# A change to a kernel

A Trainium2 kernel in raw Bass. Each change is traced through the code before it is run; then its result is given, and at the end why.

## The inputs

From the reference program:

~~~python
kernel_name = 'mk_adj_resnorm_d2_adj_512_e12ae5'
~~~

The reference program's inputs, by name, type and shape:

~~~text
x: float32 [4096, 512]
adj: float32 [4096, 4096]
L0_gnn_weight: float32 [512, 512]
L0_gnn_weight_u: float32 [4, 128, 1]
L0_gnn_weight_v: float32 [4, 128, 1]
L0_gnn_bias: float32 [1, 512]
L0_gnn_proj_w: float32 [512, 512]
L0_gnn_proj_b: float32 [512]
L1_gnn_weight: float32 [512, 512]
L1_gnn_bias: float32 [512]
L1_gnn_node_w: float32 [512, 1]
L1_gnn_edge_w: float32 [512, 512]
~~~

## The kernel

This version passes the check below. Parts that the changes do not touch are left out, as marked.

~~~python
import numpy as np
import concourse.bass as bass
from concourse import mybir
from contextlib import ExitStack
FP32 = mybir.dt.float32
F16 = mybir.dt.float16
BF16 = mybir.dt.bfloat16
U32 = mybir.dt.uint32
ALU = mybir.AluOpType
ACT = mybir.ActivationFunctionType
AX = mybir.AxisListType
RMAX = bass.bass_isa.ReduceOp.max
RADD = bass.bass_isa.ReduceOp.add
P = 128
N = 4096
D = 512
H = 4
DH = D // H
NT = N // P
KT = D // P
IC = 512
NIC = N // IC
IT = IC // P
# ... lines 24 to 30 left out
BIG = 3.0e38
X1S = 1024.0
PSCALE = 8.317766166719343
class Map:
    def __init__(self, nc, at):
        self.nc, self.at = nc, at
    def __call__(self, name, shape, dt, width):
        size = int(np.prod(shape[1:])) * width
        t = self.nc.alloc_sbuf_tensor_at(name, shape, dt, offset=self.at)
        self.at += (size + 31) // 32 * 32
        return t
def build(nc, x, adj, w0, wu, wv, b0, pw, pb, w1, b1, nw, ew, out):
    ctx = ExitStack()
    with ctx:
        def sem(name):
# ... lines 46 to 51 stand in the diff
        k.ident = keep("ident", [P, P], FP32, 4)
        k.f12 = keep("f12", [P, 2 * H, NT], FP32, 4)
        k.expo = keep("expo", [P, 4, H, NT], FP32, 4)
        k.qm = keep("qm", [P, 2, H, NT], FP32, 4)
        k.score = keep("score", [P, NT], FP32, 4)
        k.small = keep("small", [P, 32], FP32, 4)
        k.at = keep.at
        k.bank = [ctx.enter_context(nc.psum_tensor(f"bank{i}", [P, 512], FP32)) for i in range(8)]
        project0(nc, sem, k, x, w0, wu, wv, b0, pw, pb, w1, ew, y0_dram)
# ... lines 61 to 67 stand in the diff
    eng.wait_ge(done, value)
    eng.sem_inc(passed, 1)
def flat(ap):
    return ap.rearrange("p a n -> p (a n)")
X_BYTES = H * NT * 2 * 2 * XP * 2
def project0(nc, sem, k, x, w0, wu, wv, b0, pw, pb, w1, ew, y0_dram):
    k.sup = nc.alloc_sbuf_tensor_at("sup", [P, NT, D], FP32, offset=k.at + (X_BYTES + 31) // 32 * 32)
    m = Map(nc, k.at)
    w_sb = m("w_sb", [P, KT, D], FP32, 4)
    p_sb = m("p_sb", [P, KT, D], FP32, 4)
    u_bc = m("u_bc", [P, 2, D], FP32, 4)
    bias = m("bias", [P, 2, D], FP32, 4)
    x_in = m("x_in", [P, 4, D], FP32, 4)
# ... lines 81 to 87 left out
    ident, bank = k.ident, k.bank
    l1_in, l1_peak, l1_max, l1_step = sem("p0_l1_in"), sem("p0_l1_peak"), sem("p0_l1_max"), sem("p0_l1_step")
    k.s_e, k.s_w = k.small[:, 16:17], k.small[:, 17:18]
    k.inv_e2, k.inv_w = k.small[:, 18:19], k.small[:, 19:20]
    w_in, c_in, id_done, bias_done = sem("p0_w_in"), sem("p0_c_in"), sem("p0_id_done"), sem("p0_bias_done")
    x_loaded = [sem(f"p0_x_loaded{i}") for i in range(4)]
    y_stored = [sem(f"p0_y_stored{i}") for i in range(4)]
    passed = [sem(f"p0_passed{i}") for i in range(3)]
    xb_done, xT_ps, xT_done, mm_s, mm_y = (sem("p0_" + n) for n in ("xb_done", "xT_ps", "xT_done", "mm_s", "mm_y"))
    s_done, y_done, prod_done, f_done = (sem("p0_" + n) for n in ("s_done", "y_done", "prod_done", "f_done"))
    x_t = x.rearrange("(t p) d -> p t d", p=P)
    y_t = y0_dram.rearrange("(t p) d -> p t d", p=P)
    with nc.Block() as block:
        @block.sync
        def _(sp):
            sp.dma_start(w_sb[:], w0.rearrange("(k p) d -> p k d", p=P)).then_inc(w_in, 16)
            sp.dma_start(p_sb[:], pw.rearrange("(k p) d -> p k d", p=P)).then_inc(w_in, 16)
            for u in range(4):
                sp.dma_start(x_in[:, u, :], x_t[:, u, :]).then_inc(x_loaded[u], 16)
            sp.dma_start(u_bc[:, 0, :], wu.rearrange("h d o -> (h d o)").partition_broadcast(P)).then_inc(c_in, 16)
            sp.dma_start(u_bc[:, 1, :], wv.rearrange("h d o -> (h d o)").partition_broadcast(P)).then_inc(c_in, 16)
            sp.dma_start(bias[:, 0, :], b0.rearrange("a d -> (a d)").partition_broadcast(P)).then_inc(c_in, 16)
            sp.dma_start(bias[:, 1, :], pb.partition_broadcast(P)).then_inc(c_in, 16)
# ... lines 111 to 113 left out
            with sp.Fori(1, NT // 4) as q:
                for u in range(4):
                    wait_apart(sp, y_done, q * 4 + u + 1, passed[0])
                    sp.dma_start(y_t[:, bass.ds(q * 4 + (u - 4), 1), :], y_sb[:, u:u + 1, :]).then_inc(y_stored[u], 16)
                    sp.dma_start(x_in[:, u:u + 1, :], x_t[:, bass.ds(q * 4 + u, 1), :]).then_inc(x_loaded[u], 16)
# ... lines 119 to 124 left out
        def _(pool):
            nc.gpsimd.memset(ident[:], 0.0).then_inc(id_done, 1)
            pool.wait_ge(id_done, 1)
            nc.gpsimd.affine_select(out=ident[:], in_=ident[:], compare_op=ALU.not_equal, fill=1.0, base=0,
                                    pattern=[[-1, P]], channel_multiplier=1).then_inc(id_done, 1)
            pool.wait_ge(c_in, 64)
            nc.gpsimd.tensor_tensor(out=bias[:, 0, :], in0=bias[:, 0, :], in1=bias[:, 1, :],
                                    op=ALU.add).then_inc(bias_done, 1)
            pool.wait_ge(bias_done, 1)
            with pool.Fori(0, NT // 4) as q:
                for u in range(4):
                    pool.wait_ge(x_loaded[u], q * 16 + 16)
                    pool.wait_ge(y_done, q * 4 + u + 1)
                    nc.gpsimd.tensor_tensor(out=xb[:, u, :], in0=x_in[:, u, :], in1=bias[:, 0, :],
                                            op=ALU.add).then_inc(xb_done, 1)
            pool.wait_ge(l1_peak, 2)
            nc.gpsimd.partition_all_reduce(gmax, peak, P, RMAX).then_inc(l1_max, 1)
        def transpose_tile(pe, q, u):
            pe.wait_ge(x_loaded[u], q * 16 + 16)
            pe.wait_ge(xT_done, q * 4 + u + 1)
            for j in range(KT):
                last = nc.tensor.transpose(bank[u % 2][:, j * P:(j + 1) * P], x_in[:, u, j * P:(j + 1) * P], ident[:])
            last.then_inc(xT_ps, 1)
        def project_tile(pe, q, u):
            pe.wait_ge(xT_done, q * 4 + u + 3)
            pe.wait_ge(s_done, q * 4 + u + 1)
            for j in range(KT):
                last = nc.tensor.matmul(bank[2 + u % 2][:], xT[:, u % 2, j, :], w_sb[:, j, :],
                                        start=(j == 0), stop=(j == KT - 1))
            last.then_inc(mm_s, 1)
            pe.wait_ge(y_done, q * 4 + u + 3)
            for j in range(KT):
                last = nc.tensor.matmul(bank[4 + u % 2][:], xT[:, u % 2, j, :], p_sb[:, j, :],
                                        start=(j == 0), stop=(j == KT - 1))
            last.then_inc(mm_y, 1)
        @block.tensor
        def _(pe):
# ... lines 162 to 164 left out
            with pe.Fori(0, NT // 4 - 1) as q:
# ... lines 166 to 173 left out
        def _(act):
            act.sem_inc(xT_done, 2)
            act.sem_inc(s_done, 2)
            act.sem_inc(mm_y, 2)
            def copy_xT(q, u):
                act.wait_ge(xT_ps, q * 4 + u + 1)
                act.wait_ge(mm_y, q * 4 + u + 1)
                nc.scalar.activation(xT[:, u % 2, :, :].rearrange("p k n -> p (k n)"), bank[u % 2][:],
                                     ACT.Copy).then_inc(xT_done, 1)
            def copy_s(q, u):
                act.wait_ge(mm_s, q * 4 + u + 1)
                nc.scalar.activation(flat(k.sup[:, bass.ds(q * 4 + u, 1), :]), bank[2 + u % 2][:],
                                     ACT.Copy).then_inc(s_done, 1)
            copy_xT(0, 0)
            with act.Fori(0, NT // 4 - 1) as q:
# ... lines 189 to 196 left out
        def _(dve):
            dve.sem_inc(y_done, 4)
            dve.wait_ge(c_in, 64)
            def tile(q, u, first):
                t = q * 4 + u
                dve.wait_ge(s_done, t + 3)
                st = flat(k.sup[:, bass.ds(t, 1), :]) if not isinstance(t, int) else k.sup[:, t, :]
                for i in range(2):
                    last = nc.vector.tensor_tensor(
                        out=prod[:, u % 2, i * H:(i + 1) * H, :].rearrange("p h d -> p (h d)"), in0=st,
                        in1=u_bc[:, i, :], op=ALU.mult)
                last.then_inc(prod_done, 1)
                nc.vector.tensor_reduce(out=smax[:, bass.ds(t, 1)], in_=st, axis=AX.X, op=ALU.max,
                                        apply_absolute_value=True).then_inc(f_done, 1)
                dve.wait_ge(prod_done, t + 1)
                nc.vector.tensor_reduce(out=k.f12[:, :, bass.ds(t, 1)], in_=prod[:, u % 2, :, :], axis=AX.X,
                                        op=ALU.add).then_inc(f_done, 1)
                dve.wait_ge(mm_y, t + 3)
                dve.wait_ge(xb_done, t + 1)
                if not first:
                    dve.wait_ge(y_stored[u], q * 16)
                nc.vector.tensor_tensor(out=y_sb[:, u, :], in0=bank[4 + u % 2][:], in1=xb[:, u, :],
                                        op=ALU.add).then_inc(y_done, 1)
            for u in range(4):
                tile(0, u, True)
            with dve.Fori(1, NT // 4) as q:
# ... lines 223 to 232 left out
            link(lambda v: v.tensor_scalar(k.inv_e2, k.inv_e2, k.inv_e2, None, ALU.mult))
# ... lines 234 to 236 left out
def power_of_two(link, out, peak, room):
    link(lambda v: v.tensor_scalar(out, peak, 1e-30, None, ALU.max))
    link(lambda v: v.reciprocal(out, out))
    link(lambda v: v.tensor_scalar(out, out, room, None, ALU.mult))
    link(lambda v: v.tensor_scalar(out.bitcast(U32), out.bitcast(U32), 0x7F800000, None, ALU.bitwise_and))
def linker(nc, dve, done):
    count = [0]
    def link(step):
        step(nc.vector).then_inc(done, 1)
# ... lines 246 to 248 left out
def scale_support(nc, sem, k, f2_dram):
# ... lines 250 to 255 left out
    small, bank, ident, f12 = k.small, k.bank, k.ident, k.f12
    peak, gmax, scale, ratio = small[:, 0:5], small[:, 5:10], small[:, 10:11], small[:, 11:12]
    steps, g_out, e_done, f2_ps, f2_sb, f2_out = (sem("p1_" + n) for n in
                                                  ("steps", "g_out", "e_done", "f2_ps", "f2_sb", "f2_out"))
    local_done, arg_done, cs_done, t1_dve, t1_pool, hi_done, lo_done, den_done = (sem("p1_" + n) for n in (
# ... lines 261 to 267 left out
    with nc.Block() as block:
        @block.tensor
        def _(pe):
            nc.tensor.transpose(bank[0][:, 0:P], f12[:, H:2 * H, :].rearrange("p h t -> p (h t)"),
                                ident[:]).then_inc(f2_ps, 1)
        @block.sync
        def _(sp):
# ... lines 275 to 278 left out
        def _(pool):
# ... lines 280 to 289 left out
        def _(act):
            act.wait_ge(f2_ps, 1)
            nc.scalar.activation(f2r, bank[0][:, 0:P], ACT.Copy).then_inc(f2_sb, 1)
# ... lines 293 to 299 left out
            with act.Fori(0, NT // 2) as i:
                for u in range(2):
                    t = i * 2 + u
                    for mm, ready in ((0, t1_dve), (1, t1_pool)):
                        act.wait_ge(ready, t + 1)
                        nc.scalar.activation(half(t, mm, 0), t1[:, u, mm, :].rearrange("p (h d) -> p h d", h=H),
                                             ACT.Copy).then_inc(hi_done, 1)
        @block.vector
        def _(dve):
            link = linker(nc, dve, steps)
            link(lambda v: v.tensor_reduce(out=peak[:, 0:4], in_=f12[:, 0:H, :], axis=AX.X, op=ALU.max))
            dve.sem_inc(local_done, 1)
            dve.sem_inc(lo_done, 4)
# ... lines 313 to 318 left out
            dve.sem_inc(arg_done, 1)
# ... lines 320 to 334 left out
            dve.sem_inc(arg_done, 1)
# ... lines 336 to 342 left out
            dve.sem_inc(cs_done, 1)
            def scaled(t, u):
                dve.wait_ge(lo_done, t * 2 + 1)
                nc.vector.tensor_tensor(out=t1[:, u, 0, :].rearrange("p (h d) -> p h d", h=H), in0=sup(t),
                                        in1=fac(0, t), op=ALU.mult).then_inc(t1_dve, 1)
            def low(t, u):
                for mm in range(2):
                    dve.wait_ge(hi_done, t * 2 + mm + 1)
                    nc.vector.tensor_tensor(out=half(t, mm, 1), in0=t1[:, u, mm, :].rearrange("p (h d) -> p h d", h=H),
                                            in1=half(t, mm, 0), op=ALU.subtract).then_inc(lo_done, 1)
# ... lines 353 to 360 left out
def attend0(nc, sem, k, adj, y0_dram, f2_dram, x1_dram):
# ... lines 362 to 376 left out
    bank, ident, xs = k.bank, k.ident, k.xs
# ... lines 378 to 385 left out
    s = {n: sem("a0_" + n) for n in names}
    passed = [sem(f"a0_passed{i}") for i in range(3)]
    stage_in = [sem(f"a0_stage_in{i}") for i in range(2)]
    f2_in = [sem(f"a0_f2_in{h}") for h in range(2)]
    SIGN0, EDGE0, MASK0, FREE0, APS0, AT0, PART0, Y0 = 17, 2, 3, 4, 3, 1, 4, 1
    adj_r = adj.rearrange("(c i p) n -> p c i n", i=IT, p=P)
    y0_r = y0_dram.rearrange("(c i p) d -> p c i d", i=IT, p=P)
    x1_r = x1_dram.rearrange("(c i p) d -> p c i d", i=IT, p=P)
    f2_r = f2_dram.rearrange("(h c i) p -> h c (i p)", h=H, i=IT)
    with nc.Block() as block:
        @block.sync
        def _(sp):
            def load_quad(c, q):
                for u in range(2):
                    wait_apart(sp, s["aT_ps"], (c * NP + q * 2 + u) * 2 - 2 + APS0, passed[0])
# ... lines 401 to 406 left out
            def load_f2(c, h):
                wait_apart(sp, s["sign_done"], (c * H + h - 1) * NP + SIGN0, passed[0])
# ... lines 409 to 441 left out
        def transpose_pair(pe, c, q, u):
            pe.wait_ge(stage_in[u], (c * (NP // 2) + q) * 16 + 16)
            quad = c * NQ + q
            for j in range(2):
# ... lines 446 to 449 left out
                for i in range(IT):
                    last = nc.tensor.transpose(bank[6 + j][:, i * P:(i + 1) * P],
# ... lines 452 to 454 left out
        def _(pe):
# ... lines 456 to 488 left out
        def _(act):
# ... lines 490 to 497 left out
            def signs(c, h, q, tr=None, tr_q=None):
                for u in range(2):
                    act.wait_ge(s["edge_done"], (c * H + h) * NP + q * 2 + u - 1 + EDGE0)
                    for j in range(2):
                        last = nc.scalar.activation(sign[:, u, j, :], f2b[:, h % 2, :], ACT.Sign,
                                                    bias=k.f12[:, h, bass.ds(q * 4 + 2 * u + j, 1)])
# ... lines 504 to 506 left out
            def read_out(c, h, br):
# ... lines 508 to 511 left out
                for i in range(IT):
                    last = nc.scalar.activation((part, part2)[br][:, i, :], slot(h % 2, br * IT + i), ACT.Copy,
                                                scale=k.expo[:, 2 + br, h, bass.ds(c * IT + i, 1)])
                last.then_inc(s["part_done"], 1)
            def deviation(c):
                act.wait_ge(s["mv_done"], c * 2 + 2)
                nc.scalar.activation(rstd[:], mv[:, :, 1], ACT.Sqrt).then_inc(s["std_done"], 1)
            def normalize(c):
                act.wait_ge(s["inv_done"], c * 2 + 2)
                for i in range(IT):
                    last = nc.scalar.activation(y[:, i, :], y[:, i, :], ACT.Identity, bias=mv[:, i, 0:1],
                                                scale=rstd[:, i:i + 1])
                last.then_inc(s["y_final"], 1)
# ... lines 525 to 555 left out
        def _(dve):
            dve.sem_inc(s["edge_done"], EDGE0)
            dve.sem_inc(s["aT_last"], AT0)
            dve.sem_inc(s["mask_done"], MASK0)
            dve.sem_inc(s["mask_free"], FREE0)
            def edges(c, h, q, u):
# ... lines 562 to 568 left out
                nc.vector.tensor_tensor(out=signed[:, u, :, :].rearrange("p j n -> p (j n)"),
                                        in0=sign[:, u, :, :].rearrange("p j n -> p (j n)"),
                                        in1=aT[:, bass.ds(q * 4 + 2 * u, 2), :].rearrange("p j n -> p (j n)"),
                                        op=ALU.mult).then_inc(s["edge_done"], 1)
            def branches(c, h, q, u, j):
                t4 = 2 * u + j
                dve.wait_ge(s["mask_free"], (c * H + h) * NT + q * 4 + t4 - 3 + FREE0)
                for br, op in ((0, ALU.max), (1, ALU.min)):
                    last = nc.vector.tensor_scalar(mask[:, t4, br, :], signed[:, u, j, :], 0.0,
                                                   k.qm[:, br, h, bass.ds(q * 4 + t4, 1)], op, ALU.mult)
                last.then_inc(s["mask_done"], 1)
            def copy_last(c, q):
                dve.wait_ge(s["edge_done"], edges_before(c, q))
                dve.wait_ge(s["aT_ps"], c * NT + q * 4 + 4 + APS0)
                nc.vector.tensor_copy(flat(aT[:, bass.ds(q * 4 + 3, 1), :]), bank[7][:]).then_inc(s["aT_last"], 1)
# ... lines 584 to 609 left out
            def variance(c):
                wait_apart(dve, s["stat_done"], c * IT + IT, passed[1])
                for i in range(IT):
                    last = nc.vector.bn_aggr(mv[:, i, :], stats[:, i, :])
                last.then_inc(s["mv_done"], 1)
                dve.wait_ge(s["mv_done"], c * 2 + 1)
                nc.vector.tensor_scalar(mv[:, :, 1], mv[:, :, 1], EPS, None, ALU.add).then_inc(s["mv_done"], 1)
# ... lines 617 to 619 left out
            def shift_of(c):
                dve.wait_ge(s["inv_done"], c * 2 + 1)
                nc.vector.scalar_tensor_tensor(out=mv[:, :, 0], in0=mv[:, :, 0], scalar=-1.0, in1=rstd[:],
                                               op0=ALU.mult, op1=ALU.mult).then_inc(s["inv_done"], 1)
# ... lines 624 to 653 left out
            with dve.Fori(0, NQ) as q:
                dve.wait_ge(s["aT_ps"], q * 4 + 4 + APS0)
                nc.vector.tensor_copy(flat(aT[:, bass.ds(q * 4 + 3, 1), :]), bank[7][:]).then_inc(s["aT_last"], 1)
# ... lines 657 to 668 left out
        def _(pool):
            pool.sem_inc(s["y_added"], Y0)
            def add_head(c, h):
                hh = c * H + h
                pool.wait_ge(s["part_done"], hh * 2 + 2 + PART0)
                nc.gpsimd.tensor_tensor(out=part[:], in0=part[:], in1=part2[:], op=ALU.add).then_inc(s["sum_done"], 1)
# ... lines 675 to 683 left out
                nc.gpsimd.tensor_tensor(out=ys, in0=ys, in1=part[:, :, 0:DH], op=ALU.add).then_inc(s["y_added"], 1)
            with pool.Fori(0, NIC) as c:
                for h in range(H):
                    add_head(c, h)
def project1(nc, sem, k, w1, nw, ew, x1_dram):
    m = Map(nc, k.at)
    k.hT = m("hT", [P, 2, KT, N], F16, 2)
# ... lines 691 to 694 left out
    x_in = m("x1_in", [P, 2, IT, D], FP32, 4)
    xT = m("x1T", [P, 2, 2, KT, IC], F16, 2)
    n_bc = m("n_bc", [P, D], FP32, 4)
    prod = m("prod1", [P, IT, D], FP32, 4)
    assert m.at <= nc.sbuf_usable_end, m.at
    bank, ident, small = k.bank, k.ident, k.small
    PASSES = ((0, 0), (0, 1), (1, 0))
    steps, n_in, w_high, w_low, xT_ps, xT_high, xT_low, mm, hi, lo, prod_done, score_done, node_max, \
        node_exp, node_sum = (sem("p2_" + n) for n in (
            "steps", "n_in", "w_high", "w_low", "xT_ps", "xT_high", "xT_low", "mm", "hi", "lo",
            "prod_done", "score_done", "node_max", "node_exp", "node_sum"))
    w_in = [sem(f"p2_w_in{i}") for i in range(2)]
    passed = [sem(f"p2_passed{i}") for i in range(3)]
    x_loaded = [sem(f"p2_x_loaded{i}") for i in range(2)]
    x1_r = x1_dram.rearrange("(c i p) d -> p c i d", i=IT, p=P)
    NJ = KT + IT
    with nc.Block() as block:
        @block.sync
        def _(sp):
            def load_x(c2, u):
                wait_apart(sp, score_done, c2 * 2 + u + 1, passed[0])
                wait_apart(sp, xT_low, (c2 * 2 + u) * KT - 2 * KT + 2 + 2 * KT, passed[0])
                sp.dma_start(x_in[:, u, :, :], x1_r[:, bass.ds(c2 * 2 + u, 1), :, :].rearrange(
# ... lines 718 to 724 left out
            with sp.Fori(1, NIC // 2) as c2:
# ... lines 726 to 728 left out
        def _(pool):
# ... lines 730 to 734 left out
        def _(pe):
            def transposes(c2, u):
                c = c2 * 2 + u
                pe.wait_ge(x_loaded[u], c2 * 16 + 16)
                for j in range(KT):
                    pe.wait_ge(xT_low, c * KT + j + 1)
                    for i in range(IT):
                        last = nc.tensor.transpose(bank[j % 2][:, i * P:(i + 1) * P],
                                                   x_in[:, u, i, j * P:(j + 1) * P], ident[:])
                    last.then_inc(xT_ps, 1)
            def product(c2, u, j):
# ... lines 746 to 748 left out
                for a, b in PASSES:
                    for i in range(KT):
# ... lines 751 to 756 left out
                        last = nc.tensor.matmul(bank[2 + j % 4][:], left, right, start=(n == 0), stop=(n == 11))
                        n += 1
                last.then_inc(mm, 1)
            def chunk(c2, u, following, first=False):
                pe.wait_ge(xT_low, (c2 * 2 + u) * KT + KT + 2)
                for j in range(NJ):
                    if first and j % KT == 0:
# ... lines 764 to 768 left out
            chunk(0, 0, (0, 1), first=True)
            with pe.Fori(0, NIC // 2 - 1) as c2:
# ... lines 771 to 773 left out
        def place(c2, u, j, part):
            c = c2 * 2 + u
            if j < KT:
                return k.hT[:, part, j, bass.ds(c * IC, IC)]
            return flat(k.v[:, part, bass.ds(c * IT + (j - KT), 1), :])
        @block.scalar
        def _(act):
            def high_x(c2, u):
                c = c2 * 2 + u
                for j in range(KT):
                    act.wait_ge(xT_ps, c * KT + j + 1)
                    nc.scalar.activation(xT[:, u, 0, j, :], bank[j % 2][:], ACT.Copy, scale=X1S
                                         ).then_inc(xT_high, 1)
            def high(c2, u, following, first=False):
                for j in range(NJ):
                    act.wait_ge(mm, (c2 * 2 + u) * NJ + j + 1)
                    nc.scalar.activation(place(c2, u, j, 0), bank[2 + j % 4][:], ACT.Copy, scale=1.0 / X1S
                                         ).then_inc(hi, 1)
                    if j == 3 and following is not None:
                        high_x(*following)
            high_x(0, 0)
            for i, scale in enumerate((k.s_e, k.s_w)):
                act.wait_ge(w_in[i], 16)
                nc.scalar.activation(w_parts[:, i, 0, :], w_sb[:, i, :], ACT.Copy, scale=scale
                                     ).then_inc(w_high, 1)
            high(0, 0, (0, 1))
            with act.Fori(0, NIC // 2 - 1) as c2:
                high(c2, 1, (c2 + 1, 0))
                high(c2 + 1, 0, (c2 + 1, 1))
            high(NIC // 2 - 1, 1, None)
            act.wait_ge(node_max, 3)
            nc.scalar.activation(k.score[:], k.score[:], ACT.Exp, bias=small[:, 22:23],
                                 accum_out=small[:, 23:24]).then_inc(node_exp, 2)
        @block.vector
        def _(dve):
            dve.sem_inc(lo, 4)
            dve.sem_inc(score_done, 2)
            dve.sem_inc(xT_low, 2)
            link = linker(nc, dve, steps)
            def low_x(c2, u):
                c = c2 * 2 + u
                for j in range(KT):
                    dve.wait_ge(xT_high, c * KT + j + 1)
                    nc.vector.scalar_tensor_tensor(out=xT[:, u, 1, j, :], in0=bank[j % 2][:], scalar=X1S,
                                                   in1=xT[:, u, 0, j, :], op0=ALU.mult, op1=ALU.subtract
                                                   ).then_inc(xT_low, 1)
            def chunk(c2, u, following):
                c = c2 * 2 + u
                dve.wait_ge(x_loaded[u], c2 * 16 + 16)
                for i in range(IT):
                    last = nc.vector.tensor_tensor(out=prod[:, i, :], in0=x_in[:, u, i, :], in1=n_bc[:], op=ALU.mult)
                last.then_inc(prod_done, 1)
                for j in range(NJ):
                    dve.wait_ge(hi, c * NJ + j + 1)
                    nc.vector.scalar_tensor_tensor(out=place(c2, u, j, 1), in0=bank[2 + j % 4][:],
                                                   scalar=1.0 / X1S, in1=place(c2, u, j, 0),
                                                   op0=ALU.mult, op1=ALU.subtract).then_inc(lo, 1)
                    if j == 1:
                        dve.wait_ge(prod_done, c + 1)
                        nc.vector.tensor_reduce(out=k.score[:, bass.ds(c * IT, IT)], in_=prod[:], axis=AX.X,
                                                op=ALU.add).then_inc(score_done, 1)
# ... lines 835 to 837 left out
            for i, scale in enumerate((k.s_e, k.s_w)):
                dve.wait_ge(w_high, i + 1)
                nc.vector.scalar_tensor_tensor(out=w_parts[:, i, 1, :], in0=w_sb[:, i, :], scalar=scale,
                                               in1=w_parts[:, i, 0, :], op0=ALU.mult, op1=ALU.subtract
                                               ).then_inc(w_low, 1)
            dve.wait_ge(n_in, 16)
            chunk(0, 0, (0, 1))
            with dve.Fori(0, NIC // 2 - 1) as c2:
                chunk(c2, 1, (c2 + 1, 0))
                chunk(c2 + 1, 0, (c2 + 1, 1))
            chunk(NIC // 2 - 1, 1, None)
            dve.wait_ge(score_done, NIC + 2)
            link(lambda v: v.tensor_reduce(out=small[:, 20:21], in_=k.score[:], axis=AX.X, op=ALU.max))
            dve.sem_inc(node_max, 1)
            dve.wait_ge(node_max, 2)
            link(lambda v: v.tensor_scalar(small[:, 22:23], small[:, 21:22], -1.0, None, ALU.mult))
            dve.sem_inc(node_max, 1)
# ... lines 855 to 867 stand in the diff
    st = m("st1", [P, 2, 16], FP32, 4)
# ... lines 869 to 935 stand in the diff
                for j in range(4):
                    last = nc.tensor.transpose(bank[4 + g % 2][:, j * P:(j + 1) * P],
                                               pr[:, u, (g * 4 + j) * P:(g * 4 + j + 1) * P], ident[:])
                last.then_inc(s["pT_ps"], 1)
            def values(t, u, g):
                pe.wait_ge(s["lo"], t * NC + g + 3)
                if g == 0:
                    pe.wait_ge(s["sum_done"], t + 1)
                for j in range(4):
                    for a, b in ((0, 0), (0, 1), (1, 0)):
                        last = nc.tensor.matmul(bank[6 + u][:], pT[:, g % 2, a, j * P:(j + 1) * P],
# ... lines 947 to 978 stand in the diff
                nc.scalar.activation(pT[:, g % 2, 0, :], bank[4 + g % 2][:], ACT.Copy).then_inc(s["hi"], 1)
# ... lines 980 to 997 stand in the diff
            dve.sem_inc(s["s_done"], S0)
# ... lines 999 to 1010 stand in the diff
                dve.wait_ge(s["s_done"], t * NC + NC + S0)
                nc.vector.tensor_reduce(out=st[:, u, 0:1], in_=cmax[:, u, :], axis=AX.X, op=ALU.max
                                        ).then_inc(s["max_done"], 1)
                dve.wait_ge(s["max_done"], t * 3 + 1)
                nc.vector.tensor_scalar(st[:, u, 3:4], st[:, u, 0:1], k.inv_e2, -1.0, ALU.mult, ALU.mult
                                        ).then_inc(s["max_done"], 1)
                dve.wait_ge(s["max_done"], t * 3 + 2)
                nc.vector.tensor_scalar(st[:, u, 1:2], st[:, u, 3:4], PSCALE, None, ALU.add
                                        ).then_inc(s["bias_done"], 1)
                nc.vector.tensor_scalar(st[:, u, 4:5], st[:, u, 0:1], -1.0e38, k.score[:, bass.ds(t, 1)],
                                        ALU.is_gt, ALU.mult).then_inc(s["max_done"], 1)
            def low(t, u, g):
                dve.wait_ge(s["hi"], t * NC + g + 1)
                nc.vector.tensor_tensor(out=pT[:, g % 2, 1, :], in0=bank[4 + g % 2][:], in1=pT[:, g % 2, 0, :],
                                        op=ALU.subtract).then_inc(s["lo"], 1)
            def coef(t, u):
                dve.wait_ge(s["exp_done"], t + 1)
                dve.wait_ge(s["max_done"], t * 3 + 3)
                nc.vector.reciprocal(st[:, u, 5:6], st[:, u, 2:3]).then_inc(s["coef_done"], 1)
                dve.wait_ge(s["coef_done"], t * 2 + 1)
                nc.vector.tensor_scalar(st[:, u, 5:6], st[:, u, 5:6], st[:, u, 4:5], None, ALU.mult
                                        ).then_inc(s["coef_done"], 1)
            def total(t, u):
                dve.wait_ge(s["pv"], t * NC + NC + 2)
                dve.wait_ge(s["coef_done"], t * 2 + 2)
                dve.wait_ge(s["x_biased"], t + 1)
                nc.vector.scalar_tensor_tensor(out=xr[:, u, :], in0=bank[6 + u][:], scalar=st[:, u, 5:6],
                                               in1=xr[:, u, :], op0=ALU.mult, op1=ALU.add).then_inc(s["sum_done"], 1)
                dve.wait_ge(s["sum_done"], t + 3)
                nc.vector.bn_stats(st[:, u, 6:12], xr[:, u, :]).then_inc(s["stat_done"], 1)
                wait_apart(dve, s["stat_done"], t + 1, passed[2])
                nc.vector.bn_aggr(st[:, u, 14:16], st[:, u, 6:12]).then_inc(s["mv_done"], 1)
                dve.wait_ge(s["mv_done"], t * 2 + 1)
                nc.vector.tensor_scalar(st[:, u, 12:13], st[:, u, 15:16], EPS, None, ALU.add
                                        ).then_inc(s["mv_done"], 1)
            def normalize(t, u):
                dve.wait_ge(s["std_done"], t + 1)
                nc.vector.reciprocal(st[:, u, 13:14], st[:, u, 13:14]).then_inc(s["inv_done"], 1)
# ... lines 1049 to 1079 stand in the diff
        "L0_gnn_proj_b", "L1_gnn_weight", "L1_gnn_bias", "L1_gnn_node_w", "L1_gnn_edge_w"]
def kernel(**inputs):
    import numpy as _np
    import concourse.bacc as _bacc
    from concourse import mybir as _mybir
    from concourse.bass_utils import run_bass_kernel_spmd as _run
    nc = _bacc.Bacc("TRN2", target_bir_lowering=False, num_devices=1)
    arrays, args = {}, []
    for name in _INS:
        a = _np.ascontiguousarray(inputs[name])
        arrays[f"in_{name}_dram"] = a
        args.append(nc.dram_tensor(f"in_{name}_dram", a.shape, _mybir.dt.from_np(a.dtype), kind="ExternalInput").ap())
    args.append(nc.dram_tensor("out_0_dram", (N, D), FP32, kind="ExternalOutput").ap())
# ... lines 1093 to 1095 left out
~~~

## The check

Each version is built for the chip and then run in the instruction-level simulator with its race detector on. The run must end, and the outputs must be finite and agree with the reference within bounds. A version can fail by a data race, a semaphore race, a deadlock, NaN or inf, wrong values, a read of memory that it has not written, or a refusal by the build. The simulator fills memory that was never written with NaN and refuses most reads of bytes that still belong to an earlier tile. The race detector takes semaphore waits and drains, with what follows from them, as order. Queue order serves between TensorE's matmuls and transposes, except in the row-tile case below; on another engine it does not order a compute instruction's write after an earlier compute instruction's read, whatever the distance. It also counts as data races, when nothing orders them, two engines on one PSUM bank and 32-partition quadrant, reads included; two matmuls from different row tiles of one tiling mode into one bank and quadrant; and two Pool instructions in which different Q7 cores both read or both write the same 16 partitions, the cores being counted from each operand's start partition. A wait on an engine's compute instruction covers its earlier compute instructions. Most reads of SBUF or PSUM bytes last written under another tensor's name are refused, padding included.

## Change 1, to the kernel above

~~~diff
--- before.py
+++ after.py
@@ -46,6 +46,7 @@
             return ctx.enter_context(nc.semaphore(name))
         y0_dram = nc.dram_tensor("y0_scratch", [N, D], FP32).ap()
         x1_dram = nc.dram_tensor("x1_scratch", [N, D], FP32).ap()
+        e_dram = nc.dram_tensor("e_scratch", [N, N], FP32).ap()
         f2_dram = nc.dram_tensor("f2_scratch", [H * NT, P], FP32).ap()
         keep = Map(nc, (nc.sbuf_base + 31) // 32 * 32)
         k = Kept()
@@ -61,7 +62,7 @@
         scale_support(nc, sem, k, f2_dram)
         attend0(nc, sem, k, adj, y0_dram, f2_dram, x1_dram)
         project1(nc, sem, k, w1, nw, ew, x1_dram)
-        attend1(nc, sem, k, adj, b1, x1_dram, out)
+        attend1(nc, sem, k, adj, b1, x1_dram, e_dram, out)
 class Kept:
     pass
 def wait_apart(eng, done, value, passed):
@@ -855,13 +856,13 @@
             dve.wait_ge(node_sum, 1)
             link(lambda v: v.reciprocal(small[:, 25:26], small[:, 24:25]))
             link(lambda v: v.tensor_scalar(k.score[:], k.score[:], small[:, 25:26], k.inv_w, ALU.mult, ALU.mult))
-def attend1(nc, sem, k, adj, b1, x1_dram, out):
+def attend1(nc, sem, k, adj, b1, x1_dram, e_dram, out):
     m = Map(nc, k.free)
     pr = m("pr", [P, 2, N], FP32, 4)
-    NM = 4
-    QW = N // NM
-    neg = m("neg", [P, NM, QW], FP32, 4)
+    neg = m("neg", [P, N // IC, IC], FP32, 4)
     pT = m("pT", [P, 2, 2, IC], F16, 2)
+    e_row = m("e_row", [P, 2, IC], FP32, 4)
+    e_col = m("e_col", [P, 2, IT, P], FP32, 4)
     xr = m("xr", [P, 2, D], FP32, 4)
     bias = m("bias1", [P, D], FP32, 4)
     cmax = m("cmax", [P, 2, 8], FP32, 4)
@@ -869,67 +870,132 @@
     assert m.at <= nc.sbuf_usable_end, m.at
     bank, ident, hT, v = k.bank, k.ident, k.hT, k.v
     NC = N // IC
-    names = ("neg_done", "qk", "s_done", "max_done", "bias_done", "exp_done", "coef_done",
+    names = ("qk", "s_done", "max_done", "bias_done", "exp_done", "coef_done",
              "pT_ps", "hi", "lo", "pv", "x_biased", "sum_done", "stat_done", "mv_done", "std_done", "inv_done",
-             "norm_done", "b_in")
+             "norm_done", "b_in", "e_saved", "eT_ps", "eT_out")
     s = {n: sem("a1_" + n) for n in names}
     passed = [sem(f"a1_passed{i}") for i in range(3)]
-    neg_in = [sem(f"a1_neg_in{i}") for i in range(NM)]
+    neg_in = [sem(f"a1_neg_in{i}") for i in range(NC)]
+    neg_done = [sem(f"a1_neg_done{i}") for i in range(NC)]
+    e_stored = [sem(f"a1_e_stored{i}") for i in range(2)]
+    e_in = [sem(f"a1_e_in{i}") for i in range(2)]
     x_in = [sem(f"a1_x_in{i}") for i in range(2)]
     o_out = [sem(f"a1_o_out{i}") for i in range(2)]
-    S0 = 8
+    S0, ET0, OUT0 = 1, 1, 1
     adj_r = adj.rearrange("(t p) n -> p t n", p=P)
     x1_r = x1_dram.rearrange("(t p) d -> p t d", p=P)
     out_r = out.rearrange("(t p) d -> p t d", p=P)
+    e_r = e_dram.rearrange("(t p) n -> p t n", p=P)
+    eT_r = e_dram.rearrange("(c i p) n -> p c i n", i=IT, p=P)
+    def total_before(t, R, per):
+        return (t * per(R)) + (IT * sum(per(r) for r in range(R)) - IT * R * per(R))
+    def computed(R):
+        return NC - R
+    def turned(R):
+        return NC - 1 - R
+    def stored_in(j):
+        return lambda R: (NC - R - j) // 2
+    def lag(n):
+        return min(2, n)
+    def run_groups(engine, step):
+        for t in range(IT):
+            step(t, t % 2, 0)
+        for R in range(1, NC):
+            with engine.Fori(2 * R, 2 * R + 2) as i2:
+                for u in range(2):
+                    step(i2 * 2 + u, u, R)
     with nc.Block() as block:
         @block.sync
         def _(sp):
             sp.dma_start(bias[:], b1.partition_broadcast(P)).then_inc(s["b_in"], 16)
-            def tile(t, u, first=False):
-                for i in range(NM):
-                    wait_apart(sp, s["s_done"], (t - 1) * NC + 2 * i + 2 + S0, passed[0])
-                    sp.dma_start(neg[:, i:i + 1, :], adj_r[:, bass.ds(t, 1), i * QW:(i + 1) * QW]
-                                 ).then_inc(neg_in[i], 16)
-                    if i == 1:
-                        if not first:
-                            wait_apart(sp, s["norm_done"], t + 1, passed[0])
-                            sp.dma_start(out_r[:, bass.ds(t - 2, 1), :], xr[:, u:u + 1, :]).then_inc(o_out[u], 16)
-                            wait_apart(sp, o_out[u], (t - u) * 8, passed[0])
-                        sp.dma_start(xr[:, u:u + 1, :], x1_r[:, bass.ds(t, 1), :]).then_inc(x_in[u], 16)
-            tile(0, 0, True)
-            tile(1, 1, True)
-            with sp.Fori(1, NT // 2) as i2:
-                for u in range(2):
-                    tile(i2 * 2 + u, u)
+            def load_neg(t, c):
+                sp.dma_start(neg[:, c:c + 1, :], adj_r[:, bass.ds(t, 1), c * IC:(c + 1) * IC]
+                             ).then_inc(neg_in[c], 16)
+            for c in range(NC):
+                load_neg(0, c)
+            def rows(t, u):
+                if not isinstance(t, int) or t >= 2:
+                    wait_apart(sp, s["norm_done"], t + 1, passed[0])
+                    sp.dma_start(out_r[:, bass.ds(t - 2, 1), :], xr[:, u:u + 1, :]).then_inc(o_out[u], 16)
+                    wait_apart(sp, o_out[u], (t - u) * 8, passed[0])
+                sp.dma_start(xr[:, u:u + 1, :], x1_r[:, bass.ds(t, 1), :]).then_inc(x_in[u], 16)
+            def step(t, u, R, last=False):
+                n = computed(R)
+                if R:
+                    for j in range(2):
+                        sp.wait_ge(e_stored[j], 16 * total_before(IT * R, R, stored_in(j)))
+                    wait_apart(sp, s["pT_ps"], (t - 1) * NC, passed[0])
+                    sp.dma_start(pr[:, u:u + 1, 0:R * IC], e_r[:, bass.ds(t, 1), 0:R * IC]).then_inc(e_in[u], 16)
+                for i in range(NC + 1):
+                    if i < NC:
+                        c = (R + i) % NC
+                        if i == 6:
+                            rows(t, u)
+                        if not last:
+                            wait_apart(sp, s["s_done"], t * NC + i + 1 + S0, passed[0])
+                            load_neg(t + 1, c)
+                    if 2 <= i <= n:
+                        wait_apart(sp, s["eT_out"], total_before(t, R, turned) + i - 1 + OUT0, passed[0])
+                        sp.dma_start(eT_r[:, R + i - 1, :, bass.ds(t * P, P)], e_col[:, i % 2, :, :]
+                                     ).then_inc(e_stored[i % 2], 16)
+            for t in range(IT):
+                step(t, t % 2, 0)
+            for R in range(1, NC - 1):
+                with sp.Fori(2 * R, 2 * R + 2) as i2:
+                    for u in range(2):
+                        step(i2 * 2 + u, u, R)
+            for t in range(NT - IT, NT):
+                step(t, t % 2, NC - 1, last=(t == NT - 1))
             for u in range(2):
                 sp.wait_ge(s["norm_done"], NT + u + 1)
                 sp.dma_start(out_r[:, NT - 2 + u, :], xr[:, u, :]).then_inc(o_out[u], 16)
             for u in range(2):
                 sp.wait_ge(o_out[u], NT // 2 * 16)
+                sp.wait_ge(e_stored[u], 16 * total_before(NT, NC, stored_in(u)))
         @block.gpsimd
         def _(pool):
             pool.wait_ge(s["b_in"], 16)
-            with pool.Fori(0, NT // 2) as i2:
-                for u in range(2):
-                    t = i2 * 2 + u
-                    for i in range(NM):
-                        wait_apart(pool, neg_in[i], t * 16 + 16, passed[1])
-                        nc.gpsimd.tensor_scalar(neg[:, i, :], neg[:, i, :], -1.0, BIG, ALU.add, ALU.mult
-                                                ).then_inc(s["neg_done"], 1)
-                    pool.wait_ge(x_in[u], i2 * 16 + 16)
-                    nc.gpsimd.tensor_tensor(out=xr[:, u, :], in0=xr[:, u, :], in1=bias[:], op=ALU.add
-                                            ).then_inc(s["x_biased"], 1)
+            def to_mask(t, c):
+                wait_apart(pool, neg_in[c], t * 16 + 16, passed[1])
+                nc.gpsimd.tensor_scalar(neg[:, c, :], neg[:, c, :], -1.0, BIG, ALU.add, ALU.mult
+                                        ).then_inc(neg_done[c], 1)
+            def step(t, u, R, last=False):
+                if not last:
+                    for i in range(NC):
+                        to_mask(t + 1, (R + i) % NC)
+                pool.wait_ge(x_in[u], (t - u) * 8 + 16)
+                nc.gpsimd.tensor_tensor(out=xr[:, u, :], in0=xr[:, u, :], in1=bias[:], op=ALU.add
+                                        ).then_inc(s["x_biased"], 1)
+            for c in range(NC):
+                to_mask(0, c)
+            for t in range(IT):
+                step(t, t % 2, 0)
+            for R in range(1, NC - 1):
+                with pool.Fori(2 * R, 2 * R + 2) as i2:
+                    for u in range(2):
+                        step(i2 * 2 + u, u, R)
+            for t in range(NT - IT, NT):
+                step(t, t % 2, NC - 1, last=(t == NT - 1))
         @block.tensor
         def _(pe):
-            def logits(t, c):
-                pe.wait_ge(s["s_done"], t * NC + c - 3 + S0)
-                n = 0
+            pe.sem_inc(s["eT_ps"], ET0)
+            def logits(t, R, i):
+                pe.wait_ge(s["s_done"], t * NC + max(i - 2, 0) + S0)
+                c, n = R + i, 0
                 for a, b in ((0, 0), (0, 1), (1, 0)):
                     for j in range(KT):
-                        last = nc.tensor.matmul(bank[c % 4][:], hT[:, a, j, bass.ds(t * P, P)],
+                        last = nc.tensor.matmul(bank[i % 3][:], hT[:, a, j, bass.ds(t * P, P)],
                                                 hT[:, b, j, c * IC:(c + 1) * IC], start=(n == 0), stop=(n == 11))
                         n += 1
                 last.then_inc(s["qk"], 1)
+            def turn(t, R, i):
+                before = total_before(t, R, turned) + i - 1
+                pe.wait_ge(s["e_saved"], before + 1)
+                pe.wait_ge(s["eT_out"], before + OUT0)
+                for j in range(IT):
+                    last = nc.tensor.transpose(bank[3][:, j * P:(j + 1) * P], e_row[:, i % 2, j * P:(j + 1) * P],
+                                               ident[:])
+                last.then_inc(s["eT_ps"], 1)
             def transposes(t, u, g):
                 pe.wait_ge(s["exp_done"], t + 1)
                 pe.wait_ge(s["lo"], t * NC + g + 1)
@@ -947,32 +1013,41 @@
                                                 v[:, b, g * 4 + j, :], start=(g == 0 and j == 0 and a == b),
                                                 stop=(g == NC - 1 and j == 3 and a == 1))
                 last.then_inc(s["pv"], 1)
-            def step(t, u, rows=True, prev=True):
-                for c in range(NC):
-                    if rows:
-                        logits(t, c)
-                    if prev and c >= 2:
-                        transposes(t - 1, 1 - u, c - 2)
-                        if c >= 3:
-                            values(t - 1, 1 - u, c - 3)
-                if prev:
-                    transposes(t - 1, 1 - u, NC - 2)
-                    values(t - 1, 1 - u, NC - 3)
-                    transposes(t - 1, 1 - u, NC - 1)
-                    values(t - 1, 1 - u, NC - 2)
-                    values(t - 1, 1 - u, NC - 1)
-            step(0, 0, prev=False)
-            with pe.Fori(0, NT // 2 - 1) as i2:
-                step(i2 * 2 + 1, 1)
-                step(i2 * 2 + 2, 0)
-            step(NT - 1, 1)
-            step(NT, 0, rows=False)
+            def step(t, u, R):
+                n = computed(R)
+                for i in range(NC + lag(n) + 1):
+                    if i < n:
+                        logits(t, R, i)
+                    if 2 <= i <= n:
+                        turn(t, R, i - 1)
+                    if isinstance(t, int) and t == 0:
+                        continue
+                    g = i - lag(n)
+                    if 0 <= g < NC:
+                        transposes(t - 1, 1 - u, g)
+                    if 1 <= g:
+                        values(t - 1, 1 - u, g - 1)
+            run_groups(pe, step)
+            step(NT, 0, NC)
         @block.scalar
         def _(act):
+            act.sem_inc(s["pv"], 2)
+            act.sem_inc(s["eT_out"], OUT0)
             def exps(t, u):
                 act.wait_ge(s["bias_done"], t + 1)
                 nc.scalar.activation(pr[:, u, :], pr[:, u, :], ACT.Exp, bias=st[:, u, 1:2], scale=k.inv_e2,
                                      accum_out=st[:, u, 2:3]).then_inc(s["exp_done"], 1)
+            def save(t, R, i):
+                act.wait_ge(s["s_done"], t * NC + i + 1 + S0)
+                act.wait_ge(s["eT_ps"], total_before(t, R, turned) + max(i - 2, 0) + ET0)
+                nc.scalar.activation(e_row[:, i % 2, :], bank[i % 3][:], ACT.Copy).then_inc(s["e_saved"], 1)
+            def unload(t, R, i):
+                act.wait_ge(s["eT_ps"], total_before(t, R, turned) + i + ET0)
+                j = (i + 1) % 2
+                if not isinstance(t, int) or t > 0 or i > 2:
+                    act.wait_ge(e_stored[j], 16 * (total_before(t, R, stored_in(j)) + (i - 1) // 2))
+                nc.scalar.activation(e_col[:, j, :, :].rearrange("p i n -> p (i n)"), bank[3][:], ACT.Copy
+                                     ).then_inc(s["eT_out"], 1)
             def high(t, u, g):
                 act.wait_ge(s["pT_ps"], t * NC + g + 1)
                 act.wait_ge(s["pv"], t * NC + g + 1)
@@ -980,18 +1055,22 @@
             def deviation(t, u):
                 act.wait_ge(s["mv_done"], t * 2 + 2)
                 nc.scalar.activation(st[:, u, 13:14], st[:, u, 12:13], ACT.Sqrt).then_inc(s["std_done"], 1)
-            def step(t, u, prev=True):
-                exps(t, u)
-                if prev:
-                    deviation(t - 1, 1 - u)
-                for g in range(NC):
-                    high(t, u, g)
-            act.sem_inc(s["pv"], 2)
-            step(0, 0, prev=False)
-            with act.Fori(0, NT // 2 - 1) as i2:
-                step(i2 * 2 + 1, 1)
-                step(i2 * 2 + 2, 0)
-            step(NT - 1, 1)
+            def step(t, u, R):
+                n = computed(R)
+                if not isinstance(t, int) or t >= 1:
+                    exps(t - 1, 1 - u)
+                if not isinstance(t, int) or t >= 2:
+                    deviation(t - 2, u)
+                for i in range(NC + lag(n)):
+                    if 1 <= i < n:
+                        save(t, R, i)
+                    if 2 <= i <= n:
+                        unload(t, R, i - 1)
+                    g = i - lag(n)
+                    if 0 <= g and (not isinstance(t, int) or t >= 1):
+                        high(t - 1, 1 - u, g)
+            run_groups(act, step)
+            step(NT, 0, NC)
             deviation(NT - 1, 1)
         @block.vector
         def _(dve):
@@ -999,12 +1078,16 @@
             dve.sem_inc(s["lo"], 2)
             dve.sem_inc(s["norm_done"], 2)
             dve.sem_inc(s["sum_done"], 2)
-            def mask_chunk(t, u, c):
-                if c % 2 == 0:
-                    dve.wait_ge(s["neg_done"], t * NM + c // 2 + 1)
-                wait_apart(dve, s["qk"], t * NC + c + 1, passed[2])
-                nc.vector.tensor_tensor_reduce(out=pr[:, u, c * IC:(c + 1) * IC], in0=bank[c % 4][:],
-                                               in1=neg[:, c // 2, c % 2 * IC:(c % 2 + 1) * IC], scale=1.0,
+            def mask_chunk(t, u, R, i):
+                c = (R + i) % NC
+                dve.wait_ge(neg_done[c], t + 1)
+                if i < computed(R):
+                    wait_apart(dve, s["qk"], total_before(t, R, computed) + i + 1, passed[2])
+                    e = bank[i % 3][:]
+                else:
+                    wait_apart(dve, e_in[u], (t - u) * 8 - 16, passed[2])
+                    e = pr[:, u, c * IC:(c + 1) * IC]
+                nc.vector.tensor_tensor_reduce(out=pr[:, u, c * IC:(c + 1) * IC], in0=e, in1=neg[:, c, :], scale=1.0,
                                                scalar=-3.3e38, op0=ALU.add, op1=ALU.max,
                                                accum_out=cmax[:, u, c:c + 1]).then_inc(s["s_done"], 1)
             def row_max(t, u):
@@ -1049,31 +1132,33 @@
                 dve.wait_ge(s["inv_done"], t + 1)
                 nc.vector.tensor_scalar(xr[:, u, :], xr[:, u, :], st[:, u, 14:15], st[:, u, 13:14],
                                         ALU.subtract, ALU.mult).then_inc(s["norm_done"], 1)
-            def step(t, u, rows=True, prev=True, prev2=True):
-                w = 1 - u
-                for c in range(NC):
-                    if rows:
-                        mask_chunk(t, u, c)
-                    if c == 0:
-                        if prev:
-                            coef(t - 1, w)
-                        if prev2:
+            def step(t, u, R):
+                n = computed(R)
+                after_first, after_second = (not isinstance(t, int) or t >= i for i in (1, 2))
+                masked = 0
+                for i in range(NC + lag(n)):
+                    if i < n:
+                        mask_chunk(t, u, R, i)
+                        masked += 1
+                    elif i >= 4 and R < NC:
+                        for _ in range(min(1 if R < 5 else 2, NC - masked)):
+                            mask_chunk(t, u, R, masked)
+                            masked += 1
+                    if i == 0:
+                        if after_first:
+                            coef(t - 1, 1 - u)
+                        if after_second:
                             total(t - 2, u)
-                    if c == 2 and prev2:
+                    if i == 2 and after_second:
                         normalize(t - 2, u)
-                    if prev and c >= 2:
-                        low(t - 1, w, c - 2)
-                if rows:
-                    row_max(t, u)
-                if prev:
-                    low(t - 1, w, NC - 2)
-                    low(t - 1, w, NC - 1)
-            step(0, 0, prev=False, prev2=False)
-            step(1, 1, prev2=False)
-            with dve.Fori(1, NT // 2) as i2:
-                step(i2 * 2, 0)
-                step(i2 * 2 + 1, 1)
-            step(NT, 0, rows=False)
+                    g = i - lag(n)
+                    if 0 <= g and after_first:
+                        low(t - 1, 1 - u, g)
+                    if masked == NC:
+                        row_max(t, u)
+                        masked += 1
+            run_groups(dve, step)
+            step(NT, 0, NC)
             total(NT - 1, 1)
             normalize(NT - 1, 1)
 _INS = ["x", "adj", "L0_gnn_weight", "L0_gnn_weight_u", "L0_gnn_weight_v", "L0_gnn_bias", "L0_gnn_proj_w",
~~~

### Trace

**Step 1. The diff, hunk by hunk.**
- `build`: adds `e_dram` [4096, 4096] fp32 in DRAM and passes it to `attend1`.
- `attend1` buffers: `neg` becomes 8 blocks of 512 (same 16 KiB). `e_row` and `e_col` are new, 4 KiB each.
- Semaphores: `neg_in` and `neg_done` per block; `e_stored`, `e_in`, `e_saved`, `eT_ps`, `eT_out` are new; `S0` goes from 8 to 1.
- Sync: per-block `neg` loads, transposed stores to `e_dram`, reloads into `pr`.
- Pool: masks one tile ahead.
- Tensor: logits use `bank[i % 3]`, only for blocks from R up; `turn` uses bank 3.
- Scalar: `save` and `unload`; `exps` and `deviation` move one step later.
- Vector: `mask_chunk` reads PSUM or reloaded `pr`; `step` is rewritten.

**Step 2. Do the counting formulas match the trips?** Here NC=8, IT=4. `total_before(t,R,per)` equals 4·sum over r<R plus (t−4R)·per(R). For t=9, R=2, `computed`: 9·6+4·(8+7)−48 = 66 = 60+6. `Fori(2R, 2R+2)` gives t=4R..4R+3. Stores run for i=2..n: R=0 has four even and three odd, and `(NC - R - j) // 2` gives 4 and 3. For R=6 it gives 1 and 0, matching the single i=2. These counts agree.

**Step 3. Is the mirrored data right?** `turn` transposes E[t rows, block c]. The store `eT_r[:, R + i - 1, :, bass.ds(t * P, P)]` puts partition p, subblock j at row c·512+j·128+p, column t·128+n. The logits are h·hᵀ with passes (0,0),(0,1),(1,0), so the mirror equals the original up to rounding. A tile of group R needs columns 0..R·512−1, which tiles 0..4R−1 wrote with c=R. `save` copies the bank, to which the mask is never added (`mask_chunk` writes its sum to `pr`), so the reload is unmasked and is masked once.

**Step 4. Can the reload precede a store, or overwrite a live row?** Sync waits for both `e_stored[j]` at `16 * total_before(IT * R, R, stored_in(j))`: for R=1, 256 and 192, every store of tiles 0..3. It also waits `pT_ps` at (t−1)·8, all transposes of tiles 0..t−2, the last readers of `pr[:, u]`; those waited on `exp_done`. Vector waits `e_in[u]` at (t−u)·8−16: t=4 gives 16, t=5 gives 16, t=31 gives 224, the fourteenth load on slot 1. Both directions close.

**Step 5. Are logits banks reused too soon?** Logits i rewrites bank i%3, last holding i−3. It waits `s_done` at t·8+max(i−2,0)+1, so mask i−3 is done. Scalar also reads that bank in `save`. On the Tensor queue `turn(i-2)` was issued at iteration i−1 and waits `e_saved` for chunk i−2, so save i−3 is covered too. Chunk 0 has no save. Across tiles, logits 0 waits for all eight masks of the previous tile, and the previous `turn(n-1)` waited for its last save. With n=1 there is neither save nor turn. The save of chunk i itself follows mask i through `s_done` t·8+i+2, so the two readers never meet on a bank.

**Step 6. Bank 3 and the staging slots.** `turn` i waits `eT_out` at before+1, all earlier unloads. `unload` i waits `eT_ps` at total+i+1, its own turn. `save` i writes `e_row[i % 2]` after i−2 turns of this tile, or, for i=1 and 2, after all earlier tiles' turns. `unload` i writes `e_col[(i + 1) % 2]`, which the store at i+1 reads. Its `e_stored` wait adds (i−1)//2: i=3 gives 1 on slot 0, i=4 gives 1 on slot 1, i=7 gives 3. The skipped cases, t=0 with i=1,2, are first uses. Only one store per slot is in flight, so partial DMA increments, which the Trainium skill's DMA page warns can mix when transfers share a semaphore, cannot mix.

**Step 7. The mask pipeline.** Block c=(R+i)%8 of tile t is the i-th mask, and `load_neg(t + 1, c)` waits for exactly that count. Pool then waits `neg_in[c]` at (t+1)·16+16, and Vector waits `neg_done[c]` at t+2 for tile t+1. A group change alters the order only, because the semaphores are per block. At t=31 `last` skips both the load and the mask.

**Step 8. Does Vector mask eight chunks in every group?** R=0: i=0..7. R=1: seven, then one at i=7. R=4: four, then one at each of i=4..7. R=5: three, then 2, 2, 1 at i=4,5,6. R=6: two, then three pairs. R=7: one, then 2, 2, 2, 1 at i=4..7. `row_max` follows once and `masked` becomes 9, so `range` of a negative number adds nothing. For R=8 nothing is masked; coef, total, normalize and eight lows run.

**Step 9. Could the engines cycle?** Within tile t, iteration i: Tensor does logits i, turn i−1, transposes i−2, values i−3; Scalar does save i, unload i−1, high i−2; Vector does mask i, low i−2. Mask i needs logits i; save i needs mask i; turn i−1 needs save i−1, one iteration back. High g needs values g−2, which needs low g−2, both earlier. At iteration 0 Vector's `total(t-2)` needs `pv` from Tensor step t−1 and `x_biased` from Pool step t−2. Scalar's `deviation(t-2)` waits only for that total.

Sync holds store i−1 behind mask i. Mask i needs turn i−2 issued, hence unload i−3, hence the store of block i−5, issued at i−4. `rows` at i=6 needs normalize(t−2), done at Vector's iteration 2. The reload at step t needs transposes of t−2, issued in Tensor step t−1. With lag 1 or 0 the same order holds. No cycle appears.

**Step 10. Write-after-read on `pr`, `st`, `cmax`.** Computed masks of tile t overwrite `pr[:, u]` read by transposes of t−2; Vector's last `low(t-2, u, 7)` waited `hi`, which waited `pT_ps`. `row_max(t)` rewrites `st` 0, 1, 3, 4: `coef(t-2)` waited `exp_done` and `max_done`, and `total(t-2)` waited `coef_done`. `cmax` is covered by the same `max_done`. In-place masking reads and writes the same elements, with both SBUF inputs at partition 0, so the Vector page's hang condition on differing quadrants is not met.

**Step 11. Space and legality.** `k.free` is set in omitted lines, so the sum cannot be formed exactly. With `hT` 65536 and `v` probably 65536 bytes, kept 4864, and 67776 here, about 203712 plus the base is below 208 KiB (212992) by about 9 KiB. Pool touches SBUF only, bank outputs are 512 fp32, and `ident` persists from `keep`. About 18 semaphores are added; the total cannot be formed.

**Step 12. Weighing.** No fault was found. The riskiest access is the reload `pr[:, u:u + 1, 0:R * IC]` from `e_dram`, closed by the two `e_stored` waits before it and the `pT_ps` wait. What remains is the unprinted `k.free` and the unprinted semaphore total. A pass is the forecast.

Verdict before the run: it passes the check (chance of passing: 87 in 100).

### Result

The version passed the check.

## Why change 1 passed

A near version failed with a data race:

~~~text
PsumBankConflict: PSUM bank conflict (core 0): DVE READ(bank1) and the earlier Activation READ(bank1) both use PSUM bank 1, partitions 0-31, and nothing orders them: the earlier instruction is Activation instruction #1743 and engine DVE is only synchronized with Activation instructions through #1742.
Prior Instruction I-20307 : ACT Activation wait:S[a1_eT_ps]>=1 out=[dt.float32@e_row_12072_set+512:[[1024, 128], [1, 512]]] in=[dt.float32@bank1_set:[[512, 128], [1, 512]], 0, 1, 0] func=ActivationFunctionType.Copy  update:S[a1_e_saved]++1
[cut]
~~~

From that version to this one:

~~~diff
--- before.py
+++ after.py
@@ -1039,5 +1039,5 @@
                                      accum_out=st[:, u, 2:3]).then_inc(s["exp_done"], 1)
             def save(t, R, i):
-                act.wait_ge(s["qk"], total_before(t, R, computed) + i + 1)
+                act.wait_ge(s["s_done"], t * NC + i + 1 + S0)
                 act.wait_ge(s["eT_ps"], total_before(t, R, turned) + max(i - 2, 0) + ET0)
                 nc.scalar.activation(e_row[:, i % 2, :], bank[i % 3][:], ACT.Copy).then_inc(s["e_saved"], 1)
~~~

The easiest place to break is a logits bank with two readers. Vector's `mask_chunk` takes `e = bank[i % 3][:]`, and Scalar's `save` copies the same bank into `e_row`. The rule comes from the PSUM skill page and the message: two engines on one bank and quadrant conflict, reads included.

Here `act.wait_ge(s["s_done"], t * NC + i + 1 + S0)` holds the copy until mask i has finished. With t=0, i=1, S0=1 it waits for 3: the initial 1 plus masks 0 and 1.

The near version waited on `qk` instead, for 2. `mask_chunk` at i=1 waits on the same count, so one matmul group released both readers. Its message fits: Activation writes `e_row` at +512 (slot 1) from bank1 after `a1_eT_ps` >= 1, and DVE reads bank1 with nothing between them. That the DVE read is mask 1 of tile 0 is likely; the message does not print it.

The later refill is ordered too: `turn(i-2)`, earlier on the Tensor queue than logits i, waits `e_saved`, so save i-3 has finished before its bank is rewritten and masked again.

On a chip, the PSUM page reports Scalar-read against Vector-read collisions on every execute measured there, so the near fault would matter; this kernel on a chip is not run.

The trace in hindsight. Step 5 decided it: it takes `s_done` at t·8+i+2 and concludes that the two readers never meet on a bank, which is what the near run confirms. Recounted: 66 for `computed` at t=9; 256 and 192 for the reload; 224 at t=31; 203712 bytes; 18 added semaphores. Step 11 rested on the left-out `k.free` and guessed the shape of `v`; the pass settles that space and the semaphore total suffice. Step 12 named the `pr` reload as riskiest, while the near version shows the shared bank read was the fragile place.

To carry over. When a second engine is added as a reader of a PSUM bank, check that it waits for the first reader's completion and not merely for the matmul that released them both. Check also that the next matmul into the bank waits for both readers.
